# A change to a kernel

A Trainium2 kernel in raw Bass. Each change is traced through the code before it is run; then its result is given, and at the end why.

## The kernel

This version passes the check below. Parts that the changes do not touch are left out, as marked.

~~~python
import math
from contextlib import ExitStack
import concourse.bass as bass
from concourse import mybir
F32 = mybir.dt.float32
F32R = mybir.dt.float32r
BF16 = mybir.dt.bfloat16
I32 = mybir.dt.int32
U32 = mybir.dt.uint32
ALU = mybir.AluOpType
ACT = mybir.ActivationFunctionType
AX = mybir.AxisListType
P = 128
D = 256
# ... lines 15 to 24 left out
E, TOPK, NGRP = 32, 2, 2
NE = E * NGRP
HID = 128
WCOL = KC * 2 * HID + D
HALF = E // 2
EPS = 1e-5
BIG = float(2.0 ** 100)
SLOTS = NGRP * TOPK
class When:
    def __init__(self, u, p, n, first, last, base=0):
        self.u, self.p, self.n, self.first, self.last, self.base = u, p, n, first, last, base
        assert base % n == 0
    def live(self, lag):
        return not isinstance(self.u, int) or self.first <= self.item(lag) < self.last
# ... lines 39 to 42 left out
    def among(self, lag, n):
        return isinstance(self.u, int) and self.item(lag) < self.first + n
# ... lines 45 to 52 left out
def at(number, n, first, last):
    return When(number // n, number % n, n, first, last)
# ... lines 55 to 58 left out
class Steps:
    def __init__(self, eng, sem, size, item):
        self.eng, self.sem, self.base, self.size, self.n = eng, sem, item * size, size, 0
# ... lines 62 to 65 left out
    def need(self, n=None):
        self.eng.wait_ge(self.sem, self.base + (self.n if n is None else n))
# ... lines 68 to 78 left out
def due(n, after, count):
    b, odd = divmod(n - after, 2)
    return b if not odd and 0 <= b < count else None
# ... lines 82 to 85 left out
def bank_before(n, name, nb):
    for use in range(use_of(n, name) - JBANKS, use_of(n, name) - 6 * len(EVEN + ODD), -JBANKS):
# ... lines 88 to 92 left out
        elif due(then, AFTER[prior], nb) is not None:
            return prior, due(then, AFTER[prior], nb) + 1
    return None
def decoder_layer(nc, xT, x, cT, mask, wq, wk, wv, wo, xwq, xbq, xwk, xbk, xwv, xbv, xwo, xbo,
                  r0, g0, u0, d0, r1, g1, u1, d1, out):
    NB = x.shape[0]
    N = NB * P
    TILES = NB * TOPK + E
    NT = NGRP * TILES
    PACK = 4
    SPARE = 4
    ROW = D + 16
    CODE, OWNER = D, D + 1
    x2_d = nc.dram_tensor("x2_d", (N, D), F32).ap()
    xs_d = [nc.dram_tensor(f"xs{g}_d", (TILES * P, ROW), F32).ap() for g in range(NGRP)]
    y_d = nc.dram_tensor("y_d", (SPARE * P + N * SLOTS, D), F32).ap()
    y_of_token = y_d[SPARE * P:SPARE * P + N * SLOTS, :].rearrange("(t s) d -> t (s d)", s=SLOTS)
    acc_d = nc.dram_tensor("acc_d", (N, D), F32).ap()
    keep = ExitStack()
    with keep:
        def tile(stack, name, shape, dt=F32):
            return stack.enter_context(nc.sbuf_tensor(name, shape, dt))
        def sem(name):
            return keep.enter_context(nc.semaphore(name))
        banks = [keep.enter_context(nc.psum_tensor(f"bank{i}", [P, 512], F32)) for i in range(8)]
        ident = tile(keep, "ident", [P, P])
        ones_b = tile(keep, "ones_b", [P, P], BF16)
        picked = tile(keep, "picked", [P, NE], BF16)
        weight = tile(keep, "weight", [P, NB, SLOTS])
        CHUNK = 8
        PLACES = 7 * CHUNK
        PIECES = 2 * KC + 1
        CHUNK_LOAD = 16 * PIECES
        moe_at = -(-nc.sbuf_base // 32) * 32
        moe = nc.alloc_sbuf_tensor_at("moe", [P, PLACES, WCOL], F32, offset=moe_at)
# ... lines 128 to 133 stand in the diff
            place = (group * E + first) % PLACES
            dst = moe[:, place:place + n, :]
            if piece < 2 * KC:
                k, j = divmod(piece, 2)
                eng.dma_start(dst[:, :, piece * HID:(piece + 1) * HID],
                              (gate, up)[j][first:first + n, k * P:(k + 1) * P, :].rearrange("e p h -> p e h")).then_inc(moe_in, 16)
            else:
                eng.dma_start(dst[:, :, KC * 2 * HID:WCOL],
                              down[first:first + n, :, :].rearrange("e p d -> p e d")).then_inc(moe_in, 16)
        def first_half(eng, half):
            if half:
                eng.wait_ge(moe_in, 2 * CHUNK_LOAD)
            for piece in range(PIECES):
                for c in (0, 1):
                    load_piece(eng, 0, half * HALF + c * CHUNK, CHUNK, piece)
        def tiles_with(b):
            return min(2 * (b + 1) + E, TILES)
        with ExitStack() as one:
# ... lines 152 to 159 left out
            assert nc.sbuf_base == moe_at + E * WCOL * 4
# ... lines 161 to 169 left out
            iota_e = sb("iota_e", [P, E])
            code = sb("code", [P, SLOTS])
# ... lines 172 to 198 left out
            top8, top8i = sb("top8", [P, NGRP, 8]), sb("top8i", [P, NGRP, 8], U32)
            below = sb("below", [P, NE + NGRP])
            soft = below
            soft_sum, soft_inv = sb("soft_sum", [P, NGRP]), sb("soft_inv", [P, NGRP])
            choice = [sb(f"choice{p}", [P, NGRP, TOPK]) for p in (0, 1)]
            hot = [sb(f"hot{p}", [P, NGRP, TOPK, E]) for p in (0, 1)]
            hot_b = sb("hot_b", [P, NGRP, E], BF16)
            rank_b = sb("rank_b", [P, SLOTS])
            place = [sb(f"place{p}", [P, SLOTS], I32) for p in (0, 1)]
            xrow = [sb(f"xrow{p}", [P, SLOTS, ROW]) for p in (0, 1)]
            blocks, first, beyond, rank_first, new_first = (
                sb(n, [P, NGRP, E]) for n in ("blocks", "first", "beyond", "rank_first", "new_first"))
            step_first, rows_of = new_first, beyond
            opened, free_block, same_group = (sb(n, [P, NGRP, 1 + E]) for n in ("opened", "free_block", "same_group"))
            opens = opened[:, :, 1:1 + E]
            SCORES, PV, JB = banks[0:4], banks[4], banks[5:8]
            HALVES = (slice(0, P // 2), slice(P // 2, P))
            ROWS = P // 4
            ALL = 4 * NB
# ... lines 218 to 229 left out
            placed = [sem(f"placed{p}") for p in (0, 1)]
# ... lines 231 to 237 left out
            yT_in, xyT_in = sem("yT_in"), sem("xyT_in")
            made = {n: sem(f"made_{n}") for n in AFTER}
            moved = {n: sem(f"moved_{n}") for n in AFTER}
            x1_ready, x1b_ready, x2_ready = sem("x1_ready"), sem("x1b_ready"), sem("x2_ready")
            xmask_ready = sem("xmask_ready")
            soft_ready = sem("soft_ready")
            hot_ready, place_ready, xrow_ready, owner_in = sem("hot_ready"), sem("place_ready"), sem("xrow_ready"), sem("owner_in")
            filled, open_step, first_ready, rows_of_ready = (
                sem(n) for n in ("filled", "open_step", "first_ready", "rows_of_ready"))
            inv_ready, xinv_ready = sem("inv_ready"), sem("xinv_ready")
            place_step, norm1_step, norm2_step, route_step, weigh_step = (
                sem(n) for n in ("place_step", "norm1_step", "norm2_step", "route_step", "weigh_step"))
            var_ready, rsqrt_ready = ([sem(f"{n}{w}") for w in (1, 2)] for n in ("var_ready", "rsqrt_ready"))
            W_IN = 12 * 16
# ... lines 252 to 258 stand in the diff
                n = i - FIRST_CLEAR + 1
                return min(8 * min(n, LEAD) + 2 * max(n - LEAD, 0), TILES)
            def clears_for(b):
                n = 0
                while clear_to(FIRST_CLEAR + n - 1) < tiles_with(b):
                    n += 1
                return n
            staged = [sem(f"staged{p}") for p in (0, 1)]
            split_first, split_high, split_low = sem("split_first"), sem("split_high"), sem("split_low")
            HIGH_DONE = [(split_first, 1), (split_high, 1), (split_high, 2), (split_high, 3)]
            LOW_DONE = [(split_first, 2), (split_first, 3), (split_low, 1), (split_low, 2)]
            split_weights = (wq_s, wk_s, wv_s, wo_s)
            xk_others, xk_ready = sem("xk_others"), sem("xk_ready")
            x_high, x_split, y_high, y_split = sem("x_high"), sem("x_split"), sem("y_high"), sem("y_split")
            def steps_of(double_step):
                for n in range(FROM, TO + 1):
                    double_step(n)
            def heads_of(m):
                return divmod(m, 2) if 0 <= m < 2 * NB else None
            def live(m):
                return 0 <= m < 2 * NB
            def job_of(n, name):
                return due(n, AFTER[name], NB)
# ... lines 282 to 310 left out
            def split_pair(n):
                pair, rest = divmod(n + 5, 4)
                return pair if not rest and 1 <= pair < NB // 2 else None
            with nc.Block() as block:
                @block.sync
                def _(sp):
# ... lines 317 to 332 left out
                    for k in range(KC):
                        for g, r in enumerate((r0, r1)):
                            sp.dma_start(router_s[:, k, g * E:(g + 1) * E], r[k * P:(k + 1) * P, :]).then_inc(weights_in, 16)
                    stage(2, wv)
                    stage(3, wo)
                    def double_step(n):
                        pair = split_pair(n + 3)
                        if pair is not None:
                            sp.wait_ge(x_split, pair)
                            load_pair(pair)
                        b = due(n, 1, NB)
                        if b is not None:
# ... lines 345 to 347 left out
                        b = due(n, 2, NB)
                        if b is not None:
                            wait(sp, moved["o1"], b)
                            sp.dma_start(x_s[:, :], x[bass.ds(b, 1), :, :].rearrange("o p n -> (o p) n")).then_inc(x_in, 16)
                        b = due(n, 3, NB)
                        if b is not None:
                            wait(sp, xmask_ready, b)
                            sp.dma_start(mask_s[:, :], mask[bass.ds(b, 1), :, :].rearrange("o p n -> (o p) n")).then_inc(mask_in, 16)
                        b = due(n, 9, NB)
                        if b is not None:
# ... lines 358 to 361 left out
                        if n == 2 * NB - 1:
                            sp.wait_ge(made["v1"], NB)
                            first_half(sp, 0)
                        if n == 2 * NB + 2:
                            sp.wait_ge(mixed, 2 * NB)
                            first_half(sp, 1)
                    def clear_blocks(i):
                        first, last = clear_to(i - 1), clear_to(i)
                        if first == last:
                            return
                        if i == FIRST_CLEAR:
                            sp.wait_ge(consts, 1)
                        wait(sp, cleared, CLEAR * (i - FIRST_CLEAR))
                        for xs in xs_d:
                            sp.dma_start(xs[first * P:last * P, :].rearrange("(n p) d -> p n d", p=P),
                                         blank[:, :, :].broadcast_to([P, last - first, ROW])).then_inc(cleared, 16)
                    steps_of(double_step)
# ... lines 379 to 389 stand in the diff
                        p = pair % 2
                        pool.wait_ge(x_high, pair + 1)
                        nc.gpsimd.tensor_tensor(xT_p[p][1][:, :, :, :], xT_s[:, :, :, :], xT_p[p][0][:, :, :, :].bitcast(F32), ALU.subtract).then_inc(x_split, 1)
                    nc.gpsimd.memset(blank[:, :, :], 0.0).then_inc(consts, 1)
                    nc.gpsimd.memset(ident[:, :], 0.0).then_inc(consts, 1)
                    nc.gpsimd.memset(ones_b[:, :], 1.0 / P).then_inc(consts, 1)
                    nc.gpsimd.memset(causal[:, :], 0.0).then_inc(consts, 1)
                    nc.gpsimd.memset(before_b[:, :], -1.0 / P).then_inc(consts, 1)
                    nc.gpsimd.memset(own8[:, :], 1.0).then_inc(consts, 1)
                    nc.gpsimd.iota(code[:, :], pattern=[[1, SLOTS]], base=SPARE * P, channel_multiplier=SLOTS,
                                   allow_small_or_imprecise_dtypes=True).then_inc(consts, 1)
                    nc.gpsimd.iota(iota_e[:, :], pattern=[[1, E]], base=0, channel_multiplier=0,
                                   allow_small_or_imprecise_dtypes=True).then_inc(consts, 1)
                    nc.gpsimd.memset(blocks[:, :, :], 0.0).then_inc(consts, 1)
                    nc.gpsimd.memset(first[:, :, :], 0.0).then_inc(consts, 1)
                    nc.gpsimd.memset(same_group[:, :, 0:1], 0.0).then_inc(consts, 1)
                    nc.gpsimd.memset(same_group[:, :, 1:1 + E], 1.0).then_inc(consts, 1)
# ... lines 407 to 417 left out
                    nc.gpsimd.affine_select(out=causal[:, :], in_=causal[:, :], compare_op=ALU.is_ge, fill=-BIG,
                                            base=0, pattern=[[-1, P]], channel_multiplier=1).then_inc(consts, 1)
                    nc.gpsimd.affine_select(out=before_b[:, :], in_=before_b[:, :], compare_op=ALU.is_ge, fill=0.0,
                                            base=0, pattern=[[-1, P]], channel_multiplier=1).then_inc(consts, 1)
                    nc.gpsimd.affine_select(out=own8[:, :], in_=own8[:, :], compare_op=ALU.is_ge, fill=0.0,
                                            base=0, pattern=[[-XD, XPC]], channel_multiplier=1).then_inc(consts, 1)
                    pool.wait_ge(consts, 24)
                    nc.gpsimd.affine_select(out=own8[:, :], in_=own8[:, :], compare_op=ALU.is_ge, fill=0.0,
                                            base=XD - 1, pattern=[[XD, XPC]], channel_multiplier=-1).then_inc(consts, 1)
                    pool.wait_ge(consts, 25)
                    nc.gpsimd.tensor_tensor(own_half[:, :], own8[:, 0:XHALF], own8[:, XHALF:XPC], ALU.add).then_inc(consts, 1)
                    pool.wait_ge(consts, 26)
                    nc.gpsimd.tensor_tensor(own_head[:, :], own_half[:, 0:2], own_half[:, 2:4], ALU.add).then_inc(consts, 1)
# ... lines 431 to 435 left out
                    def split_y(m):
                        b, g = heads_of(m)
                        c = slice(g * PH, (g + 1) * PH)
# ... lines 439 to 444 left out
                    def spread_keys(b):
                        keys = xkD[:, b % 2, :, :, :]
                        pool.wait_ge(moved["xk"], b + 1)
                        nc.gpsimd.tensor_tensor(keys[:, :, 1, :], keys[:, :, 0, :], spread(own_head[:, 1:2], 2, P).broadcast_to([P, KC, P]),
                                                ALU.mult).then_inc(xk_others, 1)
                        pool.wait_ge(xk_others, b + 1)
                        nc.gpsimd.tensor_tensor(keys[:, :, 0, :], keys[:, :, 0, :], spread(own_head[:, 0:1], 2, P).broadcast_to([P, KC, P]),
                                                ALU.mult).then_inc(xk_ready, 1)
# ... lines 453 to 455 left out
                    def open_blocks(b):
# ... lines 457 to 459 left out
                        steps.done(g.tensor_tensor(new_first[:, :, :], free_block[:, :, 0:E], blocks[:, :, :], ALU.subtract))
                        g.tensor_tensor(blocks[:, :, :], blocks[:, :, :], opens, ALU.add)
                        steps.need(1)
                        steps.done(g.tensor_tensor(step_first[:, :, :], new_first[:, :, :], first[:, :, :], ALU.subtract))
                        g.tensor_copy(opened[:, :, 0:1], free_block[:, :, E:1 + E])
                        steps.need(2)
                        steps.done(g.tensor_tensor(rows_of[:, :, :], beyond[:, :, :], step_first[:, :, :], ALU.mult))
                        steps.done(g.tensor_tensor(new_first[:, :, :], opens, step_first[:, :, :], ALU.mult))
                        steps.need(3)
                        g.tensor_tensor(rows_of[:, :, :], rank_first[:, :, :], rows_of[:, :, :], ALU.add).then_inc(rows_of_ready, 1)
                        steps.need(4)
                        g.tensor_tensor(first[:, :, :], first[:, :, :], new_first[:, :, :], ALU.add).then_inc(first_ready, 1)
                    def token_rows(b):
                        p = b % 2
                        wait(pool, placed[p], b // 2 * PLACED)
                        pool.wait_ge(x2_ready, b + 1)
                        nc.gpsimd.tensor_copy(xrow[p][:, :, 0:D], spread(x2[p][:, :], 1, SLOTS))
                        nc.gpsimd.tensor_scalar(xrow[p][:, :, CODE], code[:, :], float(b * P * SLOTS), None, ALU.add).then_inc(xrow_ready, 1)
                    def scatter(b, slots):
                        p = b % 2
                        if 0 in slots:
                            pool.wait_ge(xrow_ready, b + 1)
                            pool.wait_ge(place_ready, b + 1)
                            pool.wait_ge(owner_in, b + 1)
                            pool.wait_ge(cleared, CLEAR * clears_for(b))
                        for j in slots:
                            nc.gpsimd.indirect_dma_start(
                                xs_d[j // TOPK][:, :], bass.IndirectOffsetOnAxis(ap=place[p][:, j:j + 1].bitcast(U32), axis=0),
                                xrow[p][:, j, :], None).then_inc(placed[p], 16)
                    def double_step(n):
                        if live(n - 2):
                            split_y(n - 2)
                        b = due(n, 4, NB)
                        if b is not None:
                            spread_keys(b)
# ... lines 495 to 501 stand in the diff
                        if b is not None:
                            root(1, b)
                        b = due(n, 4, NB)
                        if b is not None:
# ... lines 506 to 512 stand in the diff
                        if b is not None:
                            root(0, b)
# ... lines 515 to 520 stand in the diff
                @block.tensor
                def _(pe):
                    def chunks(out_ap, lhs, rhs, n=KC):
                        for k in range(n):
                            last = nc.tensor.matmul(out_ap, lhs(k), rhs(k), start=(k == 0), stop=(k == n - 1))
                        return last
                    def split_chunks(out_ap, lhs, rhs, n):
                        todo = [(k, *hs) for k in range(n) for hs in PASSES]
                        for i, (k, a, b) in enumerate(todo):
                            last = nc.tensor.matmul(out_ap, lhs(a, k), rhs(b, k), start=(i == 0), stop=(i == len(todo) - 1))
                        return last
                    def free_bank(n, name):
                        prior = bank_before(n, name, NB)
                        if prior:
                            wait(pe, xyT_in if prior[0] == "xy" else moved[prior[0]], prior[1])
                    def job(n, name):
                        b = job_of(n, name)
                        if b is None:
# ... lines 539 to 612 left out
                    def cross_score(x):
# ... lines 614 to 618 left out
                        for r in range(4):
                            rows = slice(r * ROWS, (r + 1) * ROWS)
# ... lines 621 to 623 left out
                    def turn(n):
# ... lines 625 to 630 left out
                        for h in range(GH):
                            for side in (0, 1):
                                half = slice(side * P // 2, (side + 1) * P // 2)
# ... lines 634 to 636 left out
                    def cross_turn(n):
# ... lines 638 to 644 left out
                        for h in range(GH):
                            for side in (0, 1):
                                half = slice(side * P // 2, (side + 1) * P // 2)
# ... lines 648 to 711 left out
                def _(act):
# ... lines 713 to 748 left out
                    def move_qk(n, name):
                        b = job_of(n, name)
                        if b is None:
# ... lines 752 to 757 left out
                    def move_v(n, name):
                        b = job_of(n, name)
                        if b is not None:
# ... lines 761 to 763 left out
                    def owners(n):
                        b = due(n, 11, NB)
                        if b is None:
                            return
                        act.wait_ge(route_step, b * 6 + 6)
                        wait(act, placed[b % 2], b // 2 * PLACED)
                        nc.scalar.copy(xrow[b % 2][:, :, OWNER], choice[b % 2][:, :, :].rearrange("p g k -> p (g k)")).then_inc(owner_in, 1)
                    def soften(n):
                        b = due(n, AFTER["route"], NB)
                        if b is not None:
                            act.wait_ge(moved["route"], b + 1)
                            nc.scalar.activation(soft[:, :], below[:, :], ACT.Exp).then_inc(soft_ready, 1)
                    def move_xk(n):
                        b = job_of(n, "xk")
                        if b is None:
# ... lines 779 to 786 left out
                    def double_step(n):
# ... lines 788 to 801 left out
                        else:
# ... lines 803 to 809 left out
                            owners(n)
                        if n in (FROM, FROM + 1):
                            weight_high(nc.scalar.copy, act, n - FROM + 2)
                    steps_of(double_step)
                @block.vector
                def _(dve):
# ... lines 816 to 824 left out
                    def four_masked(dst, heads, bias, least, side):
                        for i in range(PH):
                            h = side * PH + i
                            last = nc.vector.tensor_tensor_reduce(dst[:, h, :], heads(h), bias[:, :], -1.0, float("inf"),
                                                                  ALU.add, ALU.min, least[:, h:h + 1])
# ... lines 830 to 851 left out
                    def normalise(n, side):
                        if not live(n):
                            return
                        h, count = slice(side * PH, (side + 1) * PH), 2 * n + side + 1
# ... lines 856 to 858 left out
                        nc.vector.tensor_tensor(prob[:, n % 2, h, :], prob[:, n % 2, h, :], spread(inv[:, h], 2, P), ALU.mult).then_inc(normed, 1)
                    def cross_normalise(n, side):
# ... lines 861 to 863 left out
                        h, count = slice(side * PH, (side + 1) * PH), 2 * x + side + 1
# ... lines 865 to 867 left out
                        nc.vector.tensor_tensor(xprob[:, x % 2, h, :], xprob[:, x % 2, h, :], spread(xinv[:, h], 2, P), ALU.mult).then_inc(xnormed, 1)
                    def move_transposed(n, name):
                        b = job_of(n, name)
                        if b is not None:
# ... lines 872 to 874 left out
                    def residual(n, name, w, step, total_s, other, ready, count):
# ... lines 876 to 879 left out
                        nc.vector.tensor_tensor(total_s[:, :], jb(n, name)[:, 0:D], other[:, :], ALU.add).then_inc(moved[name], 1)
# ... lines 881 to 883 left out
                    def variance(steps, w):
# ... lines 885 to 887 left out
                        nc.vector.tensor_scalar(spread_v[:, w:w + 1], mv[:, w, 1:2], EPS, None, ALU.add).then_inc(var_ready[w], 1)
                    def rank_moves(n):
                        b = due(n, 11, NB)
                        if b is None:
                            return
                        dve.wait_ge(made["rank"], b + 1)
                        rank, count = (jb(n, "rank")[:, c:c + NE].rearrange("p (g e) -> p g e", g=NGRP) for c in (0, NE))
                        wait(dve, first_ready, b)
                        nc.vector.tensor_tensor(beyond[:, :, :], rank, blocks[:, :, :], ALU.is_ge)
                        nc.vector.tensor_tensor(rank_first[:, :, :], rank, first[:, :, :], ALU.add)
                        nc.vector.tensor_tensor(opens, count, blocks[:, :, :], ALU.is_gt).then_inc(moved["rank"], 1)
                        dve.wait_ge(moved["rank"], b + 1)
                        nc.vector.tensor_tensor_scan(*(a[:, :, :].rearrange("p g e -> p (g e)") for a in (free_block, same_group, opened)), 0.0,
                                                     ALU.mult, ALU.add).then_inc(filled, 1)
                    def place_tokens(n):
                        b = due(n, 12, NB)
                        if b is None:
                            return
                        p = b % 2
                        steps = Steps(dve, place_step, 2, b)
                        dve.wait_ge(rows_of_ready, b + 1)
                        steps.done(nc.vector.tensor_tensor(hot[p][:, :, :, :], hot[p][:, :, :, :],
                                                           spread(rows_of[:, :, :], 2, TOPK), ALU.mult))
                        steps.need(1)
                        steps.done(nc.vector.tensor_reduce(rank_b[:, :], hot[p][:, :, :, :].rearrange("p g k e -> p (g k) e"), AX.X, ALU.add))
                        steps.need(2)
                        nc.vector.tensor_scalar(place[p][:, :], rank_b[:, :], float(P), None, ALU.mult).then_inc(place_ready, 1)
                    def top_two(n):
                        b = job_of(n, "route")
                        if b is None:
# ... lines 918 to 920 left out
                        lg = jb(n, "route")[:, 0:NE].rearrange("p (g e) -> p g e", g=NGRP)
                        for g in range(NGRP):
                            steps.done(nc.vector.max(top8[:, g, :], lg[:, g, :]))
                        steps.need()
                        for g in range(NGRP):
                            steps.done(nc.vector.max_index(top8i[:, g, :], top8[:, g, :], lg[:, g, :]))
                        steps.done(nc.vector.tensor_tensor(below[:, NE:NE + NGRP], top8[:, :, 1], top8[:, :, 0], ALU.subtract))
                        nc.vector.tensor_tensor(below[:, 0:NE].rearrange("p (g e) -> p g e", g=NGRP), lg,
                                                top8[:, :, 0:1].broadcast_to([P, NGRP, E]), ALU.subtract).then_inc(moved["route"], 1)
                        steps.need(4)
                        steps.done(nc.vector.tensor_copy(choice[b % 2][:, :, :], top8i[:, :, 0:TOPK]))
                    def weigh(n):
                        b = due(n, 10, NB)
                        if b is None:
                            return
                        steps = Steps(dve, weigh_step, 4, b)
                        w_batch = weight[:, bass.ds(b, 1), :].rearrange("p o (g k) -> p (o g) k", g=NGRP)
                        dve.wait_ge(route_step, b * 6 + 6)
                        steps.done(nc.vector.tensor_tensor(hot[b % 2][:, :, :, :].rearrange("p g k e -> p (g k) e"), spread(iota_e[:, :], 1, SLOTS),
                                                           spread(choice[b % 2][:, :, :].rearrange("p g k -> p (g k)"), 2, E), ALU.is_equal))
                        dve.wait_ge(soft_ready, b + 1)
                        steps.done(nc.vector.tensor_reduce(soft_sum[:, :], soft[:, 0:NE].rearrange("p (g e) -> p g e", g=NGRP), AX.X, ALU.add))
                        steps.need(1)
                        steps.done(nc.vector.tensor_tensor(hot_b[:, :, :], hot[b % 2][:, :, 0, :], hot[b % 2][:, :, 1, :], ALU.add))
# ... lines 945 to 947 left out
                        nc.vector.tensor_tensor(picked[:, :], picked[:, :], hot_b[:, :, :].rearrange("p g e -> p (g e)"), ALU.add).then_inc(hot_ready, 1)
                        steps.need(4)
                        nc.vector.tensor_scalar(w_batch[:, :, 0], soft_inv[:, :], 1.0 / NGRP, None, ALU.mult)
                        nc.vector.scalar_tensor_tensor(w_batch[:, :, 1], soft[:, NE:NE + NGRP], 1.0 / NGRP, soft_inv[:, :], ALU.mult, ALU.mult)
                    def even_step(n):
# ... lines 953 to 956 left out
                        if b2 is not None:
                            steps2 = residual(n, "o2", 1, norm2_step, sum2, x1b[b2 % 2], x1b_ready, b2 + 1)
                        normalise(n, 0)
                        if b2 is not None:
# ... lines 961 to 964 left out
                        if b is not None:
                            dve.wait_ge(made["xq"], b + 1)
                            for m in range(KC):
                                last = nc.vector.tensor_scalar(xqT[b % 2][:, m, :], jb(n, "xq")[:, m * P:(m + 1) * P], xbq_s[:, m:m + 1],
                                                               XD ** -0.5, ALU.add, ALU.mult)
                            last.then_inc(moved["xq"], 1)
                        if b2 is not None:
                            dve.wait_ge(rsqrt_ready[1], b2 + 1)
                            wait(dve, x2_out[b2 % 2], b2 // 2 * 16)
                            wait(dve, xrow_ready, b2 - 1)
                            nc.vector.tensor_scalar(x2[b2 % 2][:, :], sum2[:, :], mv[:, 1, 0:1], rs[:, 1:2],
                                                    ALU.subtract, ALU.mult).then_inc(x2_ready, 1)
                        if b is not None:
                            dve.wait_ge(mask_in, (b + 1) * 16)
                            nc.vector.tensor_scalar(xmask[b % 2][:, :], mask_s[:, :], 0.0, -BIG, ALU.is_equal, ALU.mult).then_inc(xmask_ready, 1)
                            dve.wait_ge(made["xv"], b + 1)
                            nc.vector.tensor_tensor(
                                xvD[b % 2][:, :, :].rearrange("p h (j d) -> p h j d", j=2)[:, :, :, 0:XD],
                                jb(n, "xv")[:, 0:D].rearrange("p (h j d) -> p h j d", h=4 * KC, j=2),
                                xbv_s[:, :].rearrange("p (h j d) -> p h j d", h=4 * KC, j=2), ALU.add).then_inc(moved["xv"], 1)
# ... lines 985 to 990 stand in the diff
                        cross_normalise(n - 1, 1)
                        normalise(n, 0)
                        normalise(n, 1)
                        b1 = job_of(n, "o1")
                        if b1 is not None:
                            steps1 = residual(n, "o1", 0, norm1_step, sum1, x_s, x_in, (b1 + 1) * 16)
                            variance(steps1, 0)
                        top_two(n)
                        if b1 is not None:
                            dve.wait_ge(rsqrt_ready[0], b1 + 1)
# ... lines 1001 to 1007 stand in the diff
                            x_split_high(split_pair(n))
                        cross_normalise(n, 0)
                    def double_step(n):
                        odd_step(n) if n % 2 else even_step(n)
                    steps_of(double_step)
        with ExitStack() as two:
            def sb(name, shape, dt=F32):
                return tile(two, name, shape, dt)
            sb("moe_room", [P, PLACES, WCOL])
            assert nc.sbuf_base == moe_at + PLACES * WCOL * 4
            PLACE_BITS = PLACES.bit_length()
            assert PACK == 4 and PACK * PLACE_BITS <= 24
            NQ, NX, NTO, NR, NS = 4, 10, 8, 4, 8
            assert NTO == 2 * NQ
            FIRST, COMBINE, FINAL, STORE = E + 10, 4, 9, 16
            LAST_CHUNK = TILES + 11
            STEPS = NT + E
            assert nc.sbuf_base == moe_at + PLACES * WCOL * 4
# ... lines 1026 to 1028 left out
            wraps = flat[:, 2 * NT:2 * NT + TILES]
            places = flat[:, 2 * NT + TILES:3 * NT + TILES]
            packs = [flat[:, i * (NT // PACK):(i + 1) * (NT // PACK)] for i in (0, 1)]
            tabs = sb("tabs", [1, NT // PACK], I32)
            spare_no = sb("spare_no", [P, SPARE])
            xg_s = [sb(f"xg{q}", [P, D + 2]) for q in range(NX)]
            to = sb("to", [P, NTO], I32)
# ... lines 1036 to 1044 left out
            tabs_ready, pack_step, spare_ready, to_made = (
                sem(n) for n in ("tabs_ready", "pack_step", "spare_ready", "to_made"))
            xg_in = [sem(f"xg_in{q}") for q in range(NX)]
# ... lines 1048 to 1056 left out
                for piece in range(PIECES):
                    LATER.setdefault(tile_no + 3 * piece, []).append((c * CHUNK, CHUNK, piece, 4 + c))
            for h in (0, 1):
                for piece in range(PIECES):
                    LATER.setdefault(LAST_CHUNK + 4 * h, []).append((3 * CHUNK + h * CHUNK // 2, CHUNK // 2, piece, 7 + h))
            def tiles(iteration):
                for n in range(STEPS):
                    iteration(at(n, NQ, 0, NT), n)
            def combined(n, group=None):
                for g in range(NGRP):
                    b, odd = divmod(n - g * TILES - FIRST, 2)
                    if not odd and 0 <= b < NB and group in (None, g):
                        return g, b, g * NB + b
                return None
# ... lines 1071 to 1077 stand in the diff
                                    sp.wait_ge(y_made, TILES)
                                sp.wait_ge(moe_in, after * CHUNK_LOAD)
                            load_piece(sp, 1, first, count, piece)
                        if t.live(0):
                            q, g = n % NX, n // TILES
                            wait(sp, to_made, n - NX + 1)
                            sp.dma_start(xg_s[q][:, :], xs_d[g][(n - g * TILES) * P:(n - g * TILES + 1) * P, 0:D + 2]).then_inc(xg_in[q], 16)
                        done = combined(n - STORE)
                        if done:
                            g, b, k = done
                            p = k % NS
                            if g:
                                sp.wait_ge(out_ready, b + 1)
                                sp.dma_start(out[b, :, :], sums[p][:, :]).then_inc(stored[p], 16)
# ... lines 1092 to 1095 left out
                    for q in range(NQ):
                        sp.wait_ge(y_out[q], 16 * (NT // NQ))
                    for p in range(NS):
                        sp.wait_ge(stored[p], 16 * (NGRP * NB // NS))
                @block.gpsimd
                def _(pool):
# ... lines 1102 to 1105 left out
                    def iteration(t, n):
                        last = combined(n - COMBINE - 3, 1)
                        if last:
                            g, b, k = last
                            pool.wait_ge(var2_ready, b + 1)
                            r = slice(b % NR, b % NR + 1)
# ... lines 1112 to 1120 left out
                def _(pe):
                    pe.wait_ge(tabs_ready, 1)
                    word, next_word, at_place = (pe.alloc_register(n) for n in ("word", "next_word", "at_place"))
                    columns = [pe.alloc_register(f"column{q}") for q in range(NQ)]
                    loads = [pe.alloc_register(f"load{q}") for q in range(NQ)]
                    pe.reg_load(next_word, tabs[0:1, 0:1])
                    def find_weights(t, group):
                        q = t.slot(0)
                        if t.p == 0:
                            pe.reg_mov(word, next_word)
                        pe.reg_alu(at_place, word, q * PLACE_BITS, ALU.logical_shift_right)
                        pe.reg_alu(at_place, at_place, 2 ** PLACE_BITS - 1, ALU.bitwise_and)
                        pe.reg_alu(columns[q], at_place, WCOL, ALU.mult)
                        pe.reg_alu(at_place, at_place, CHUNK.bit_length() - 1, ALU.logical_shift_right)
                        if group:
                            pe.reg_alu(at_place, at_place, 4, ALU.add)
                        pe.reg_alu(at_place, at_place, (6, 7)[group], ALU.bitwise_and)
# ... lines 1138 to 1143 stand in the diff
                        return pe.snap(columns[q], min_val=0, max_val=(PLACES - 1) * WCOL)
                    def iteration(t, n):
                        if t.live(1):
                            gate_up, load = column(t.slot(1)), pe.snap(loads[t.slot(1)], min_val=0, max_val=9 * CHUNK_LOAD)
                        if t.live(0):
                            q = t.slot(0)
                            pe.wait_ge(xg_in[n % NX], (n // NX + 1) * 16)
                            wait(pe, xgt_in, t.item(1))
                            for k in range(KC):
                                last = nc.tensor.transpose(XB[q % 2][:, k * P:(k + 1) * P], xg_s[n % NX][:, k * P:(k + 1) * P], ident[:, :])
                            last.then_inc(xgt_made, 1)
                        if t.live(1):
                            q = t.slot(1)
                            pe.wait_ge(moe_in, load)
# ... lines 1158 to 1165 left out
                        if t.live(0):
                            find_weights(t, int(n >= TILES))
# ... lines 1168 to 1180 left out
                def _(act):
                    def iteration(t, n):
# ... lines 1183 to 1192 left out
                            q = t.slot(1)
                            act.wait_ge(gu_made, t.item(1) + 1)
                            nc.scalar.activation(gate_s[q % 2][:, :], GB[q % 2][:, 0:HID], ACT.Silu).then_inc(gate_in, 1)
                        now = combined(n)
                        if now:
                            g, b, k = now
                            wait(act, stored[k % NS], k // NS * 16)
                            act.dma_start(sums[k % NS][:, :], (x2_d, acc_d)[g][b * P:(b + 1) * P, :]).then_inc(sums_in[k % NS], 16)
                            wait(act, sum_ready, k - NR + 1)
                            for q in range(NQ):
                                act.wait_ge(y_out[q], 16 * -(-(g * TILES + tiles_with(b) - q) // NQ))
                            act.dma_start(rows[:, k % NR, :, :].rearrange("p j d -> p (j d)"),
                                          y_of_token[b * P:(b + 1) * P, g * TOPK * D:(g + 1) * TOPK * D]).then_inc(rows_in[k % NR], 16)
                    tiles(iteration)
# ... lines 1207 to 1224 stand in the diff
                    def iteration(t, n):
                        if t.live(1):
                            q, m = t.slot(1), t.item(1)
                            dve.wait_ge(gate_in, m + 1)
                            wait(dve, ht_made, t.item(2))
# ... lines 1230 to 1235 stand in the diff
                            dve.wait_ge(rows_in[k % NR], (k // NR + 1) * 16)
                            dve.wait_ge(sums_in[k % NS], (k // NS + 1) * 16)
                            s = sums[k % NS]
                            v.scalar_tensor_tensor(s[:, :], rows[:, k % NR, 0, :], weight_of(g, b, 0), s[:, :], ALU.mult, ALU.add).then_inc(part_ready, 1)
                        if t.live(3):
                            q = t.slot(3)
                            dve.wait_ge(y_made, t.item(3) + 1)
                            wait(dve, y_out[q], t.turn(3) * 16)
                            v.tensor_copy(y_s[q][:, :], YB[q % 2][:, 0:D]).then_inc(y_in, 1)
                        if now:
                            dve.wait_ge(part_ready, k + 1)
                            v.scalar_tensor_tensor(s[:, :], rows[:, k % NR, 1, :], weight_of(g, b, 1), s[:, :], ALU.mult, ALU.add).then_inc(sum_ready, 1)
                        full = combined(n - COMBINE - 1, 1)
                        if full:
# ... lines 1250 to 1253 left out
                        if known:
# ... lines 1255 to 1259 left out
                            v.tensor_scalar(ve[:, r:r + 1], mv2[:, r, 1:2], EPS, None, ALU.add).then_inc(var2_ready, 1)
                        last = combined(n - FINAL, 1)
                        if last:
# ... lines 1263 to 1265 left out
                            v.tensor_scalar(s[:, :], s[:, :], mv2[:, r, 0:1], rstd[:, r:r + 1], ALU.subtract, ALU.mult).then_inc(out_ready, 1)
# ... lines 1267 to 1302 left out
~~~

## The check

Each version is built for the chip and then run in the instruction-level simulator with its race detector on. The run must end, and the outputs must be finite and agree with the reference within bounds. A version can fail by a data race, a semaphore race, a deadlock, NaN or inf, wrong values, a read of memory that it has not written, or a refusal by the build. The simulator fills memory that was never written with NaN and refuses most reads of bytes that still belong to an earlier tile.

## Change 1, to the kernel above

~~~diff
--- before.py
+++ after.py
@@ -128,6 +128,8 @@
         moe_cols = moe[:, :, :].rearrange("p e n -> p (e n)")
         owners = nc.alloc_sbuf_tensor_at("owners", [1, NT, 2], F32, offset=moe_at + PLACES * WCOL * 4)
         owners_in = sem("owners_in")
+        KNOWN = 8
+        EARLY = 2 * (NB - KNOWN)
         moe_in = sem("moe_in")
         def load_piece(eng, group, first, n, piece):
             gate, up, down = ((g0, u0, d0), (g1, u1, d1))[group]
@@ -252,7 +254,8 @@
             PLACED = 16 * SLOTS
             CLEAR = 16 * NGRP
             FIRST_CLEAR, LEAD = -1, 5
-            FROM, TO = -4, 2 * NB + 13
+            FROM, TO = -4, 2 * NB + 11
+            DRAIN = NB - 5
             def clear_to(i):
                 if i < FIRST_CLEAR:
                     return 0
@@ -379,11 +382,12 @@
                     sp.wait_ge(cleared, CLEAR * clears_for(NB - 1))
                     for p in (0, 1):
                         sp.wait_ge(x2_out[p], 16 * (NB // 2))
+                    for b in (NB - KNOWN - 2, NB - KNOWN - 1):
+                        sp.wait_ge(placed[b % 2], PLACED * (b // 2 + 1))
+                    sp.dma_start(owners[:, 0:EARLY, :],
+                                 xs_d[0][0:EARLY * P, :].rearrange("(n p) d -> p n d", p=P)[0:1, :, CODE:OWNER + 1]).then_inc(owners_in, 16)
                     for p in (0, 1):
                         sp.wait_ge(placed[p], PLACED * (NB // 2))
-                    for g in range(NGRP):
-                        sp.dma_start(owners[:, g * TILES:(g + 1) * TILES, :],
-                                     xs_d[g].rearrange("(n p) d -> p n d", p=P)[0:1, :, CODE:OWNER + 1]).then_inc(owners_in, 16)
                 @block.gpsimd
                 def _(pool):
                     def x_low(pair):
@@ -495,7 +499,7 @@
                         b = due(n, 12, NB)
                         if b is not None:
                             open_blocks(b)
-                        b = due(n, 14, NB)
+                        b = due(n, 14, DRAIN)
                         if b is not None:
                             scatter(b, (0, 1))
                         b = due(n, 8, NB)
@@ -506,7 +510,7 @@
                             wait(pool, moved["o2"], b - 1)
                             pool.wait_ge(x1_ready, b + 1)
                             nc.gpsimd.tensor_tensor(x1b[b % 2][:, :], x1[b % 2][:, :], xbo_s[:, :], ALU.add).then_inc(x1b_ready, 1)
-                        b = due(n, 15, NB)
+                        b = due(n, 15, DRAIN)
                         if b is not None:
                             scatter(b, (2, 3))
                         b = due(n, 3, NB)
@@ -515,6 +519,9 @@
                         b = due(n, 11, NB)
                         if b is not None:
                             token_rows(b)
+                        b = due(n, 13, NB)
+                        if b is not None and b >= DRAIN:
+                            scatter(b, range(SLOTS))
                         if split_pair(n) is not None:
                             x_low(split_pair(n))
                     steps_of(double_step)
@@ -985,6 +992,9 @@
                         weigh(n)
                         cross_normalise(n, 0)
                     def odd_step(n):
+                        late = n >= 2 * DRAIN + 13
+                        if late:
+                            place_tokens(n - 1)
                         masked(n)
                         cross_masked(n)
                         move_transposed(n, "x2t")
@@ -1001,7 +1011,8 @@
                             wait(dve, x1b_ready, b1 - 1)
                             nc.vector.tensor_scalar(x1[b1 % 2][:, :], sum1[:, :], mv[:, 0, 0:1], rs[:, 0:1],
                                                     ALU.subtract, ALU.mult).then_inc(x1_ready, 1)
-                        place_tokens(n - 1)
+                        if not late:
+                            place_tokens(n - 1)
                         rank_moves(n)
                         if split_pair(n) is not None:
                             wait(dve, made["v1"], 2 * split_pair(n) - 2)
@@ -1071,7 +1082,14 @@
             with nc.Block() as block:
                 @block.sync
                 def _(sp):
+                    def other_owners():
+                        sp.dma_start(owners[:, EARLY:TILES, :],
+                                     xs_d[0][EARLY * P:TILES * P, :].rearrange("(n p) d -> p n d", p=P)[0:1, :, CODE:OWNER + 1]).then_inc(owners_in, 16)
+                        sp.dma_start(owners[:, TILES:NT, :],
+                                     xs_d[1].rearrange("(n p) d -> p n d", p=P)[0:1, :, CODE:OWNER + 1]).then_inc(owners_in, 16)
                     def iteration(t, n):
+                        if n == NX - 1:
+                            other_owners()
                         for first, count, piece, after in LATER.get(n, ()):
                             if piece == 0:
                                 if n == LAST_CHUNK:
@@ -1138,6 +1156,8 @@
                         pe.reg_alu(at_place, at_place, (2, 5)[group], ALU.add)
                         pe.reg_alu(at_place, at_place, CHUNK_LOAD, ALU.mult)
                         pe.reg_alu(loads[q], at_place, 2 * CHUNK_LOAD, ALU.max)
+                        if t.p == 2 and t.u + 1 == EARLY // PACK:
+                            pe.wait_ge(tabs_ready, 2)
                         if t.p == 2 and t.u + 1 < NT // PACK:
                             pe.reg_load(next_word, tabs[0:1, bass.ds(t.u + 1, 1)])
                     def column(q):
@@ -1207,18 +1227,26 @@
                 @block.vector
                 def _(dve):
                     v = nc.vector
-                    dve.wait_ge(owners_in, 16 * NGRP)
-                    v.tensor_scalar(wraps, owners[:, TILES:NT, 1], float(PLACES - E), -float(PLACES), ALU.is_ge, ALU.mult).then_inc(pack_step, 1)
-                    v.tensor_copy(places[:, 0:TILES], owners[:, 0:TILES, 1])
+                    def pack(first, last, at_step):
+                        words = slice(first // PACK, last // PACK)
+                        quads = places[:, first:last].rearrange("o (w n) -> o w n", n=PACK)
+                        v.scalar_tensor_tensor(packs[0][:, words], quads[:, :, 3], float(2 ** PLACE_BITS), quads[:, :, 2], ALU.mult, ALU.add).then_inc(pack_step, 1)
+                        dve.wait_ge(pack_step, at_step + 1)
+                        v.scalar_tensor_tensor(packs[1][:, words], packs[0][:, words], float(2 ** PLACE_BITS), quads[:, :, 1], ALU.mult, ALU.add).then_inc(pack_step, 1)
+                        dve.wait_ge(pack_step, at_step + 2)
+                        v.scalar_tensor_tensor(tabs[:, words], packs[1][:, words], float(2 ** PLACE_BITS), quads[:, :, 0], ALU.mult, ALU.add).then_inc(tabs_ready, 1)
+                    def pack_others():
+                        dve.wait_ge(owners_in, 16 * 3)
+                        v.tensor_scalar(wraps, owners[:, TILES:NT, 1], float(PLACES - E), -float(PLACES), ALU.is_ge, ALU.mult).then_inc(pack_step, 1)
+                        v.tensor_copy(places[:, EARLY:TILES], owners[:, EARLY:TILES, 1])
+                        dve.wait_ge(pack_step, 4)
+                        v.scalar_tensor_tensor(places[:, TILES:NT], owners[:, TILES:NT, 1], float(E), wraps, ALU.add, ALU.add).then_inc(pack_step, 1)
+                        dve.wait_ge(pack_step, 5)
+                        pack(EARLY, NT, 5)
+                    dve.wait_ge(owners_in, 16)
+                    v.tensor_copy(places[:, 0:EARLY], owners[:, 0:EARLY, 1]).then_inc(pack_step, 1)
                     dve.wait_ge(pack_step, 1)
-                    v.scalar_tensor_tensor(places[:, TILES:NT], owners[:, TILES:NT, 1], float(E), wraps, ALU.add, ALU.add).then_inc(pack_step, 1)
-                    dve.wait_ge(pack_step, 2)
-                    quads = places.rearrange("o (w n) -> o w n", n=PACK)
-                    v.scalar_tensor_tensor(packs[0], quads[:, :, 3], float(2 ** PLACE_BITS), quads[:, :, 2], ALU.mult, ALU.add).then_inc(pack_step, 1)
-                    dve.wait_ge(pack_step, 3)
-                    v.scalar_tensor_tensor(packs[1], packs[0], float(2 ** PLACE_BITS), quads[:, :, 1], ALU.mult, ALU.add).then_inc(pack_step, 1)
-                    dve.wait_ge(pack_step, 4)
-                    v.scalar_tensor_tensor(tabs[:, :], packs[1], float(2 ** PLACE_BITS), quads[:, :, 0], ALU.mult, ALU.add).then_inc(tabs_ready, 1)
+                    pack(0, EARLY, 1)
                     dve.wait_ge(spare_ready, 2)
                     def weight_of(g, b, j):
                         return weight[:, b, g * TOPK + j:g * TOPK + j + 1]
@@ -1230,6 +1258,8 @@
                             v.tensor_tensor(to[:, m % NTO:m % NTO + 1], xg_s[m % NX][:, CODE:CODE + 1], spare_no[:, m % SPARE:m % SPARE + 1],
                                             ALU.max).then_inc(to_made, 1)
                             v.tensor_tensor(h_s[q % 2][:, :], gate_s[q % 2][:, :], GB[q % 2][:, HID:2 * HID], ALU.mult).then_inc(h_in, 1)
+                        if n == NX + 4:
+                            pack_others()
                         now = combined(n - COMBINE)
                         if now:
                             g, b, k = now
~~~

### Trace

1. Hunks in diff order.
- 128: names `KNOWN = 8`, `EARLY = 2 * (NB - KNOWN)`.
- 252: `TO` drops from 2NB+13 to 2NB+11; `DRAIN = NB - 5`.
- 379: sync waits on `placed` for blocks NB-10 and NB-9, then loads `owners[:, 0:EARLY, :]`, `owners_in` +16; the two full loads go.
- 495, 506, 515: `scatter` for b < DRAIN stays at offsets 14 and 15; b >= DRAIN scatters all four slots at offset 13, after `token_rows`.
- 985, 1001: `place_tokens(n - 1)` moves to the front of late odd steps.
- 1071: sync issues `other_owners()` at n = NX-1 = 9, two DMAs, `owners_in` +16 each.
- 1138: PE waits `tabs_ready` 2 before word EARLY//PACK.
- 1207, 1230: the packing of `tabs` is split; `pack_others()` runs at n = 14. `pack_step`, `places`, `packs`, `tabs`.

2. Are EARLY tiles really known after NB-8 blocks? Each block adds 128·2 = 256 rows per group, `opens` is `count > blocks`, and a block adds at most 128 rows to one expert. So 128·blocks covers the count, and after NB-8 blocks at least 2(NB-8) = EARLY tiles are open. The scan numbers them consecutively, and the row whose rank equals the old capacity fills row 0 of a new tile. The early load reads only row 0 of each tile, which later scatters do not touch again. Closed by the counting.

3. Are the two intermediate waits on `placed` sound? For b = NB-10 and NB-9 the target is `PLACED * (b // 2 + 1)`. The next scatter of that parity follows `token_rows(b+2)`, which does `wait(pool, placed[p], b // 2 * PLACED)` with its own b, the same value. Later increments are therefore issued only after that level is reached. The level cannot be made up of mixed parts.

4. Last trips of the scatter. b = NB-6 runs at 2NB+2 and 2NB+3; b = NB-5 at 2(NB-5)+13 = 2NB+3, after it; b = NB-1 at 2NB+11 = TO. No printed phase-one action is lost: `open_blocks` ends at 2NB+10, `place_tokens(n - 1)` at 2NB+11 and `rank_moves` at 2NB+9. The clear schedule's call is left out.

5. Can the earlier scatter lock Pool against DVE? At n = 2b+13 Pool waits `place_ready` b+1. DVE makes it at the front of the same odd step, after `rows_of_ready` b+1 from Pool's step 2b+12. DVE's previous even step may need `root(1, ...)`, issued by Pool in step 2b+12, and `xrow_ready` b2-1 with b2 = b+2, from `token_rows(b)` at 2b+11. All of these precede Pool's wait. `place[p]` is rewritten only after `open_blocks(b)`, which follows the `placed` wait in `token_rows(b)`. No cycle in printed lines.

6. `late` begins at 2·DRAIN+13 = 2NB+3, exactly the step of `place_tokens(DRAIN)`. Every odd step calls it once, before `rank_moves`, which overwrites `beyond` (the same bytes as `rows_of`). The order that mattered is kept.

7. Now `owners_in`. Phase one issues DMA A, `.then_inc(owners_in, 16)`, and sync then waits only on `placed`. In phase two DVE starts with `dve.wait_ge(owners_in, 16)`. Sync issues B and C at n = 9, each +16 on that same semaphore. What makes B and C wait for A, or for DVE's wait?
- Sync at n = 0..8: `wait(sp, to_made, n - NX + 1)` has targets -9..-1, and at n = 9 the target is 0, which orders nothing. Also `other_owners()` stands before that line.
- The `LATER` waits before n = 9 can only be on `moe_in`, which sync's own weight loads raise; `y_made` is for `LAST_CHUNK` alone.
- Only at n = 10 would `to_made >= 1` put DVE's first wait in front of sync.
So A, B and C may be in flight together.

8. Does sharing a queue rescue this? The Trainium skill's DMA page says a DMA's semaphore counts engine completions, that two DMAs in flight on one semaphore can let a wait for 16 pass before the first has landed, and that completion is not FIFO per issuing engine. A's +1s can thus be mixed with those of B and C, and DVE may copy `owners[:, 0:EARLY, 1]` before A lands. The end of the first Block is a possible barrier, but no printed line waits for A there, and the other semaphores are guarded explicitly: `clear_blocks` waits for all earlier `cleared` increments before adding more, and `first_half` waits `2 * CHUNK_LOAD` between halves. The wait for 16 can be met by different increments.

9. Phase-two packing counts. Early: `pack_step` 1, then 2, 3, and `tabs_ready` 1. `pack_others`: 4 for `wraps`, 5 for the group-one places, 6, 7, `tabs_ready` 2. The waits use 1, 2, 3, 4, 5, 6, 7 and match. The uncounted `tensor_copy` is followed by a counted instruction and a wait for 5 before `pack` reads. The late wait for 48 is the total of all three DMAs, so that one is sound.

10. Does PE's wait lock with DVE? It falls at n = EARLY-2, after the gate/up part of that iteration. DVE's `pack_others` at n = 14 needs PE's n = 14 gate/up work. The order holds if EARLY-2 > 14, i.e. NB > 16. NB is not printed. `EARLY // PACK` is exact for even NB.

11. Does the early pack hit bytes that B writes? `packs` sit at the front of `flat`, whose definition is left out; `wraps` begins at 2·NT, which suggests that `owners` occupies the front. If so, early `packs[1]` covers floats NT/4 to NT/4+EARLY/4. With NB = 32 (NT 192, EARLY 48) these are 48..59, tiles 24..29, all early. With NB = 16 (NT 128, EARLY 16) they are 32..35, tiles 16 and 17, which B writes unordered. This depends on unseen lines and is not relied on.

12. Operand legality: the new DVE instructions repeat the old forms on slices of one partition, and the DMAs use the old access pattern on a row range. Nothing new is illegal.

13. Weighing. The counting argument, the scatter order and the packing steps close. The one fault on printed lines is `owners_in`: the wait for 16 is not ordered before the +16s of `other_owners()`, and A's completion is not ordered before their issue. A race detector should report it whatever the timing. A data race through overlaid `packs` is second and conditional. The forecast is a semaphore race, with doubt over what the Block boundary orders.

Verdict before the run: it fails with a semaphore race (chance of passing: 30 in 100).

### Result

The version failed with a semaphore race.

~~~text
SemaphoreRace: SP (I-75987) increments semaphore 100:owners_in from 16 to 32 and is not ordered after DVE (I-112806)'s wait for it >= 16, which can be met by SP (I-1698) (incremented it to 16) and also by this update: on hardware the wait may pass after either.
~~~

## Trying a fix

Step 7 found it: SP I-1698 is the early load A, SP I-75987 raises `owners_in` from 16 to 32 in `other_owners`, and DVE I-112806 is the wait for 16. Sync must wait for A's 16 before issuing more; `other_owners` covers both loads.

~~~diff
--- before.py
+++ after.py
@@ -1084,4 +1084,5 @@
                 def _(sp):
                     def other_owners():
+                        sp.wait_ge(owners_in, 16)
                         sp.dma_start(owners[:, EARLY:TILES, :],
                                      xs_d[0][EARLY * P:TILES * P, :].rearrange("(n p) d -> p n d", p=P)[0:1, :, CODE:OWNER + 1]).then_inc(owners_in, 16)
~~~

Both later increments now follow the full arrival of A, the increment that DVE's wait counts, so they cannot stand in for it. A was issued in phase one and depends on nothing after this wait, so no deadlock arises; the totals 16 and 48 stay. The remaining risk is a hidden fault: the overlay of `packs` on `owners` for a small NB, or the early load's bytes, which rest on left-out lines. A pass is likely. Chance of passing: 84 in 100.

The patched version passed the check.

The run confirms that `sp.wait_ge(owners_in, 16)` at the head of `other_owners` removes the reported race and that nothing behind it deadlocks; the patched version was not run on a chip. The patch cures the fault and keeps the split load. It gives up any overlap of the two later owner loads with the first, and SP's work behind them waits too. The forecast's doubts about `packs` and the early load's bytes were guesses at left-out lines.

## Why change 1 failed

For a `>=` wait, an increment that the wait did not count is safe when it is ordered after that wait, or after the increments that the wait counted; it races when ordered after neither, if it can help to meet the wait in place of one of those. The message shows this rule at work. Before the change DVE waited for `16 * NGRP`, the total of both loads, and nothing raised `owners_in` afterwards, so no other increment could meet the wait.

For a chip, the DMA page of the Trainium skill says that two DMAs in flight on one semaphore can let a wait pass before the first has landed, with stale data read. Whether the early load is still in flight at n = 9 hangs on what the end of the first `nc.Block()` waits for, which is not printed, and on timing; harm there is unclear and not run.

The trace in hindsight. The forecast before the run was right. Steps 7 and 8 decided it and hold. The result settles the last doubt of step 13: the Block boundary orders SP's later increment neither after DVE's wait nor after the early load's completion.

Step 11 rested on the left-out definition of `flat`. The patched version makes B wait for A but puts no new order between B and DVE's early packing, so the condition of step 11 did not fail that run. Step 4 left the clear schedule's call unread.

To carry over. When one load is split so that a wait covers only its first part, check that every later increment of that semaphore is ordered after that wait or after the increments it counts; otherwise add that order or give the later DMAs a semaphore of their own.
